# A change to a kernel

A Trainium2 kernel in raw Bass. Each change is traced through the code before it is run; then its result is given, and at the end why.

## The inputs

From the reference program:

~~~python
kernel_name = 'mk_adj_resnorm_d2_adj_r2_f76ee5'
~~~

The reference program's inputs, by name, type and shape:

~~~text
x: float32 [16, 512, 128]
adj: float32 [16, 512, 512]
nodemask: float32 [16, 512]
L0_gnn_weight: float32 [5, 128, 128]
L0_gnn_w_ih: float32 [384, 128]
L0_gnn_w_hh: float32 [384, 128]
L0_gnn_b_ih: float32 [384]
L0_gnn_b_hh: float32 [384]
L1_gnn_W1: float32 [5, 128, 256]
L1_gnn_b1: float32 [5, 256]
L1_gnn_W2: float32 [5, 256, 128]
L1_gnn_b2: float32 [5, 128]
L1_gnn_fusion_w: float32 [5]
~~~

## The kernel

This version passes the check below. Parts that the changes do not touch are left out, as marked.

~~~python
from contextlib import ExitStack
from math import e as EULER
import concourse.bass as bass
from concourse import mybir
ALU = mybir.AluOpType
ACT = mybir.ActivationFunctionType
AX_X = mybir.AxisListType.X
F32 = mybir.dt.float32
F16 = mybir.dt.float16
F8 = mybir.dt.float8e4
U32 = mybir.dt.uint32
P = 128
B, N, D = 16, 512, 128
L = 5
NI = N // P
K = B * L
GROUPS = [list(range(25)), [0, 1, 2, 3, 4, 5, 6, 7, 8], [0, 9, 10, 11, 12, 13, 14],
          [6, 7, 8, 12, 13, 14], [3, 4, 5, 9, 10, 11]]
G = len(GROUPS)
HID = 256
NH = HID // P
Q = 4
S = P // Q
NC = B // Q
EPS = 1e-5
WARM_UP = 6
WSCALE = 1024.0
# ... lines 28 to 43 left out
STEP_OF = {(g, l): t for t, (g, l) in enumerate(zip(GRAPH, LAYER))}
FIRST = [STEP_OF[b, 0] for b in range(B)]
FINAL = [STEP_OF[b, L - 1] for b in range(B)]
PREV = [STEP_OF[g, l - 1] if l else None for g, l in zip(GRAPH, LAYER)]
BY_DMA = 10
SPLIT = [l < L - 1 or g < BY_DMA for g, l in zip(GRAPH, LAYER)]
KEPT = [sum(SPLIT[:t + 1]) for t in range(K)]
TURNED = [3 if b < BY_DMA else 1 for b in range(B)]
SCALED = [t + (3 if b < BY_DMA else 2) for b, t in enumerate(TURNED)]
NEW_LAYER = [LAYER.index(l) for l in range(L)]
assert len(GRAPH) == K and FIRST == sorted(FIRST) and FINAL == sorted(FINAL)
# ... lines 55 to 57 left out
LOAD_X_AT = {4: 2, 5: 3, 6: 9, 7: 15, 8: 25, 9: 28, 10: 34, 11: 37, 12: 44, 13: 46, 14: 48, 15: 51}
assert all(k > CAST_AT.get(b - 3, 0) + 1 for b, k in LOAD_A_AT.items())
assert all(k > FIRST[b - 3] - 3 for b, k in LOAD_X_AT.items())
assert all(FIRST[b] >= k + 3 for b, k in CAST_AT.items())
TAIL = NC - 1
# ... lines 63 to 69 stand in the diff
BATCH_EA = {n: i + 1 for i, n in enumerate(("selt", "A01", "A2", "B0a", "B0b", "B1a", "B1b", "Sa", "Sb",
                                            "Ta", "Tb", "Db"))}
BATCH_GP = {n: i + 1 for i, n in enumerate(("zero", "sel", "ge", "le", "br", "bda", "row"))}
EARLY = K - 2
E0 = Q * TAIL
ROWS_OF = [S if max(m) >= S // 2 else S // 2 for m in GROUPS]
BIAS_ROW = len(GROUPS[0])
assert BIAS_ROW < S
assert ROWS_OF == [S] + [S // 2] * (G - 1)
COL = [sum(Q * r for r in ROWS_OF[:g]) for g in range(G + 1)]
def batch_stage(k, half):
    for name, at in BATCH_AT.items():
# ... lines 82 to 84 left out
def runs_of(members):
    runs = []
    for m in members:
        if runs and runs[-1][-1] == m - 1:
            runs[-1].append(m)
        else:
            runs.append([m])
    return runs
def graph_net_kernel(nc, x, adj, nodemask, weight, w_ih, w_hh, b_ih, b_hh, W1, b1, W2, b2, fusion_w, out):
    ctx = ExitStack()
    with ctx:
        def sb(name, shape, dt):
            return ctx.enter_context(nc.sbuf_tensor(name, shape, dt))
        def pb(name, shape):
            return ctx.enter_context(nc.psum_tensor(name, shape, F32))
        def sem(name):
            return ctx.enter_context(nc.semaphore(name))
        A8 = sb("A8", [P, B, NI, N], F8)
        HT = sb("HT", [P, B, 2, N], F16)
        H = sb("H", [P, B, N], F32)
        AS = sb("AS", [P, 3, NI, N], F32)
# ... lines 106 to 108 left out
        AG = sb("AG", [P, 2, 2, N], F16)
        Y = sb("Y", [P, 4, NI, D], F32)
        YM = sb("YM", [P, NI, D], F32)
        R = sb("R", [P, N], F32)
        Z = sb("Z", [P, N], F32)
        T = sb("T", [P, N], F32)
        ZH = sb("ZH", [P, N], F32)
# ... lines 116 to 119 left out
        IDF = sb("IDF", [P, P], F32)
        I32 = sb("I32", [P, S], F32)
        rows_m, rows_i, rows_h, rows_1 = 0, B * NI, B * NI + 3, B * NI + 6
        ROWS = sb("ROWS", [rows_1 + G * NH, P], F32)
        COLS = sb("COLS", [P, rows_1 + G * NH], F32)
        MASK = COLS[:, 0:rows_i].rearrange("p (b i) -> p b i", b=B)
        BI = COLS[:, rows_i:rows_h]
        BH = COLS[:, rows_h:rows_1]
        B1 = COLS[:, rows_1:].rearrange("p (g j) -> p g j", g=G)
        ST = sb("ST", [P, NI, 6], F32)
        ZST = sb("ZST", [P, 6], F32)
        ZSTB = sb("ZSTB", [P, TAIL, 6], F32)
# ... lines 132 to 138 stand in the diff
        X1 = sb("X1", [P, NC, D], F32)
        CM = sb("CM", [P, G, S], F32)
        CMT = sb("CMT", [P, G, S], F32)
        FW = sb("FW", [P, G], F32)
        FX = sb("FX", [P, G], F32)
# ... lines 144 to 155 left out
        scr = BD[:, :, :, :, :].rearrange("p g c q s -> p (g c q s)")
# ... lines 157 to 162 left out
        y_flat = Y[:, :, :, :].rearrange("p s i d -> p (s i d)")
        y_end = G * NC * S
# ... lines 165 to 167 left out
        AMF = y_flat[:, 0:y_end].rearrange("p (x m) -> p x m", m=S)
# ... lines 169 to 175 left out
        pF = pb("pF", [P, N])
        pC = pb("pC", [P, N])
        pA2 = pb("pA2", [P, 2, N])
# ... lines 179 to 186 left out
        AGE = as_flat[:, 7 * D:8 * D].bitcast(F16).rearrange("p (h q n) -> p h q n", h=2, q=Q)
        HP = as_flat[:, 8 * D:9 * D].rearrange("p (q n) -> p q n", q=Q)
# ... lines 189 to 196 left out
        BDD = as_part(4080, TAIL * P).rearrange("p (c x) -> p c x", c=TAIL)
        SELT = as_part(4464, P)
        BDA = as_part(2928, TAIL * WIDE).rearrange("p (c x) -> p c x", c=TAIL)
        SEL = as_part(720, P)
        GM = as_part(848, PACK)
        BR = as_part(976, PACK)
        RDB = as_part(0, TAIL * D)
        def packed(t, g):
            return t[:, :, SLOT[g - 1]:SLOT[g]]
# ... lines 206 to 211 stand in the diff
        AGC = pC[:, 0:S]
        ld_x = [sem(f"ld_x{i}") for i in range(3)]
        ld_xr = [sem(f"ld_xr{i}") for i in range(3)]
        ld_a = [sem(f"ld_a{i}") for i in range(3)]
        ld_a0 = [sem(f"ld_a0_{i}") for i in range(NI)]
# ... lines 217 to 277 left out
        f_mm = sem("f_mm")
        f_ym = sem("f_ym")
        f_y = sem("f_y")
        f_st = sem("f_st")
        f_mv = sem("f_mv")
# ... lines 283 to 288 stand in the diff
        c_mm = sem("c_mm")
        c_ea = sem("c_ea")
        g_mm = sem("g_mm")
        g_ea = sem("g_ea")
        g_gp = sem("g_gp")
# ... lines 294 to 320 left out
        def _(sp):
# ... lines 322 to 343 left out
            def turn_back(b):
                sp.wait_ge(h_lo, KEPT[FINAL[b]])
# ... lines 346 to 351 left out
            def store_y(b):
                sp.wait_ge(f_on, b + 1)
                if E0 <= b < B - 2:
                    sp.wait_ge(f_dn, b - E0 + 1)
                if b >= B - 2:
                    sp.wait_ge(f_dv, b - B + 3)
                sp.dma_start(out[b, S:P, :], Y[S:P, b % 4, 0, :]).then_inc(st_y[b % 4], 16)
                sp.dma_start(out[b, P:N, :].rearrange("(i p) d -> p i d", p=P),
                             Y[:, b % 4, 1:NI, :]).then_inc(st_y[b % 4], 16)
            def store_z(c):
                sp.wait_ge(g_zo, 1)
                sp.dma_start(out[Q * c:Q * c + Q, 0:S, :], FUB[:, c, :]).then_inc(st_z, 16)
# ... lines 364 to 394 left out
        def _(pool):
# ... lines 396 to 409 left out
            def natural_lo(t):
                b = GRAPH[t]
                pool.wait_ge(nat_hi, b + 1)
                g_.tensor_tensor(NAT[:, t % 2, 1, :, :], XS[:, b % 3, :, :], NAT[:, t % 2, 0, :, :],
                                 ALU.subtract).then_inc(nat_lo, 1)
            def first_state(t):
# ... lines 416 to 421 left out
                g_.tensor_tensor(H[:, b, :], HT[:, b, 0, :], HT[:, b, 1, :], ALU.add).then_inc(hm, 1)
            def kept_share(k):
# ... lines 424 to 429 left out
                g_.tensor_tensor(ZH[:, :], Z[:, :], H[:, b, :], ALU.mult).then_inc(zh_p, 1)
            def halves(b):
# ... lines 432 to 434 left out
                g_.tensor_tensor(YM[:, :, :], y_halves(b)[:, 0], y_halves(b)[:, 1], ALU.add).then_inc(f_sum, 1)
            def state_lo(k):
                b = GRAPH[k]
                pool.wait_ge(h_hi, KEPT[k])
                g_.tensor_tensor(HT[:, b, 1, :], H[:, b, :], HT[:, b, 0, :], ALU.subtract).then_inc(h_lo, 1)
            def residual(b):
                pool.wait_ge(f_ym, b + 1)
                if b >= 4:
                    pool.wait_ge(st_y[b % 4], 32 * (b // 4))
                pool.wait_ge(ld_xr[b % 3], 16 * (b // 3 + 1))
                g_.tensor_tensor(Y[:, b % 4, :, :], YM[:, :, :], XR[:, b % 3, :, :], ALU.add).then_inc(f_y, 1)
            def inverse_root(b):
# ... lines 447 to 453 stand in the diff
                g_.tensor_tensor(RS[:, 4 + TAIL, 0:1], VE[:, 4 + TAIL, 0:1], NHALF[:, 0:1], ALU.pow).then_inc(z_p, 1)
            def inverse_roots_batch():
                pool.wait_ge(g_z, 3)
                g_.tensor_tensor(RS[:, 4:4 + TAIL, 0], VE[:, 4:4 + TAIL, 0], NHALF[:, 0:TAIL], ALU.pow).then_inc(g_rs, 1)
            def prepare_batch(k):
                at = [sum(len(m) for m in GROUPS[1:g]) for g in range(1, G + 1)]
# ... lines 460 to 467 left out
                elif k == 56:
                    for g in range(1, G):
                        n, j = len(GROUPS[g]), 0
                        dst = SEL[:, SLOT[g - 1]:SLOT[g]].rearrange("p (q j) -> p q j", q=Q)
                        src = IDF[:, :].rearrange("p (q n) -> p q n", q=Q)
                        for run in runs_of(GROUPS[g]):
                            last = g_.tensor_copy(dst[:, :, j:j + len(run)], src[:, :, run[0]:run[-1] + 1])
                            j += len(run)
# ... lines 476 to 487 stand in the diff
                        rows = BD[:, 0, 0:TAIL, :, 0:len(GROUPS[0])].rearrange("p c q n -> p (c q) n")
                        g_.tensor_scalar(rows, rows, IDF[:, BIAS_ROW:BIAS_ROW + 1], None, ALU.add).then_inc(g_gp, 1)
                elif k == 57:
                    for g in range(1, G):
                        part = GM[:, SLOT[g - 1]:SLOT[g]]
                        last = g_.affine_select(out=part, in_=part, compare_op=ALU.is_ge, fill=0.0, base=-SLOT[g - 1],
                                                pattern=[[0, SLOT[g] - SLOT[g - 1]]], channel_multiplier=1)
                    last.then_inc(g_gp, 1)
                    pool.wait_ge(g_gp, BATCH_GP["ge"])
                    for g in range(1, G):
                        part = GM[:, SLOT[g - 1]:SLOT[g]]
                        last = g_.affine_select(out=part, in_=part, compare_op=ALU.is_ge, fill=0.0, base=SLOT[g] - 1,
                                                pattern=[[0, SLOT[g] - SLOT[g - 1]]], channel_multiplier=-1)
                    last.then_inc(g_gp, 1)
                    for g in range(1, G):
                        part = BR[:, SLOT[g - 1]:SLOT[g]]
                        last = g_.affine_select(out=part, in_=part, compare_op=ALU.not_equal, fill=1.0,
                                                base=-(PACK + g - 1), pattern=[[0, SLOT[g] - SLOT[g - 1]]],
                                                channel_multiplier=1)
                    last.then_inc(g_gp, 1)
            def early_messages(k):
                g_.tensor_copy(HP[:, GRAPH[k] - E0, :], H[:, GRAPH[k], 0:S])
                if k == K - 2:
                    g_.tensor_copy(HP[:, Q - 1, :], H[:, B - 1, 0:S])
                pool.wait_ge(ag_lo, k + 1)
                g_.tensor_copy(AGE[:, :, GRAPH[k] - E0, :], AG[:, k % 2, :, 0:S]).then_inc(e_ag, 1)
            def early_share():
                pool.wait_ge(e_z, 1)
                g_.tensor_tensor(ZHE.rearrange("p (q n) -> p q n", q=Q), ZE.rearrange("p (q n) -> p q n", q=Q),
                                 HP, ALU.mult).then_inc(e_zh, 1)
            def early_root():
                pool.wait_ge(e_var, 3)
                g_.tensor_tensor(RS[:, 4 + TAIL, 1:2], VE[:, 4 + TAIL, 1:2], NHALF[:, 0:1], ALU.pow).then_inc(e_rs, 1)
            def normalise(b, blocks):
                w = b % 4
                pool.wait_ge(f_nb, b + 1)
# ... lines 524 to 528 left out
            def link(ins):
                links[0] += 1
                ins.then_inc(bd_p, 1)
                pool.wait_ge(bd_p, links[0])
            def prepare(k):
                if k == 6:
                    pool.wait_ge(fw_x, 1)
                    g_.tensor_tensor(FW[:, :], EC[:, :], FX[:, :], ALU.pow).then_inc(fw_p, 1)
# ... lines 537 to 540 left out
                elif 8 <= k < 8 + G:
                    g = k - 8
                    if g == 0:
                        pool.wait_ge(ld_c, 16 * Q)
# ... lines 545 to 548 left out
                elif k == 13:
                    pool.wait_ge(cols_v, 2)
                    ins = g_.tensor_tensor(AMF, AMF, I32[:, None, :].to_broadcast([P, G * NC, S]), ALU.add)
                    ins.then_inc(am_p, 1)
# ... lines 553 to 558 left out
                elif 24 <= k < 24 + G:
# ... lines 560 to 562 left out
                    g_.tensor_scalar(W2S[:, g, :, :].rearrange("p j e -> p (j e)"),
                                     W2S[:, g, :, :].rearrange("p j e -> p (j e)"),
                                     FW[:, g:g + 1], None, ALU.mult).then_inc(w2_p, 1)
# ... lines 566 to 624 left out
        def _(pe):
# ... lines 626 to 704 left out
            def early_aggregate():
                pe.wait_ge(turn[(K - 1) % 2], 16 * ((K - 1) // 2))
                pe.wait_ge(g_fu, 2)
                for i in range(NI):
                    for h in range(2):
                        last = mm(AGC, NAT[:, (K - 1) % 2, h, i, :], A8[:, B - 1, i, 0:S],
                                  start=(h == 0 and i == 0), stop=(h == 1 and i == NI - 1))
                last.then_inc(e_ac, 1)
            def early_gates():
                ht = [HT[:, E0:E0 + Q, h, 0:S] for h in range(2)]
# ... lines 715 to 717 left out
                banks = [t.rearrange("p (q n) -> p q n", q=Q) for t in (pRE, pHNE, pZE, pINE)]
# ... lines 719 to 722 left out
                pe.wait_ge(e_ag, Q - 1)
# ... lines 724 to 729 left out
                product(banks[3], wc, 2, ag, True, True).then_inc(e_mm, 1)
            def early_back():
                pe.wait_ge(e_h, 2)
                tr(pA2[:, 0, 0:P], HE, IDF[:, :]).then_inc(e_tr, 1)
            def back(b):
# ... lines 735 to 740 stand in the diff
                    pe.wait_ge(t_v, K)
                elif b > BY_DMA:
                    pe.wait_ge(f_ym, b)
                for i in range(NI):
                    last = tr(BACK_BANKS[b][:, i * P:(i + 1) * P], H[:, b, i * P:(i + 1) * P], IDF[:, :])
                last.then_inc(f_mm, 1)
            def conv_a(c, bank):
                pe.wait_ge(ag_lo, K)
                pe.wait_ge(e_x, 1)
                mm(bank[:, 0:COL[1]], X1[:, c, :], BD[:, 0, c, :, :], start=True, stop=True)
                mm(bank[:, COL[1]:COL[G]].rearrange("p (g q n) -> p g q n", g=G - 1, q=Q), X1[:, c, :],
                   BD[:, 1:G, c, :, 0:S // 2], start=True, stop=True).then_inc(c_mm, 1)
# ... lines 753 to 765 left out
            def conv_d(c, groups, bank, biased=False):
                for j, g in enumerate(groups):
                    last = mm(bank[:, j * P:(j + 1) * P], BD[:, g, c, :, :].rearrange("p q n -> p (q n)"), S2[:, g, :],
# ... lines 769 to 778 left out
            wide = [t[:, 0:TAIL * P].rearrange("p (c x) -> p c x", c=TAIL) for t in (pC, pF)]
            short = pF[:, 0:TAIL * PACK].rearrange("p (c x) -> p c x", c=TAIL)
            def batch(stage):
                if stage == "prep":
                    pe.wait_ge(g_gp, BATCH_GP["bda"])
                    pe.wait_ge(ld_g, 64)
                    tr(pC[:, 0:P], SEL, IDF[:, :])
# ... lines 786 to 799 stand in the diff
                    h = int(stage[1])
                    pe.wait_ge(g_ea, BATCH_EA["B0a" if h else "A2"])
                    mm(wide[0], W1S[:, 0, h * P:(h + 1) * P], YTB[:, :, 0:P], start=True, stop=True).then_inc(g_mm, 1)
                    if h == 0:
                        pe.wait_ge(f_ym, E0)
# ... lines 805 to 810 left out
                elif stage == "S":
# ... lines 812 to 822 left out
                elif stage == "T":
# ... lines 824 to 839 left out
                elif stage == "sum":
                    pe.wait_ge(g_ea, BATCH_EA["Db"])
                    mm(pF[:, 0:TAIL * D], SELT, RDB, start=True, stop=True).then_inc(g_mm, 1)
# ... lines 843 to 911 left out
            pe.wait_ge(f_ym, B - 1)
# ... lines 913 to 925 left out
        def _(act):
            fn = nc.scalar.activation
# ... lines 928 to 932 left out
            def load_weights(k):
                if k == 3:
                    act.dma_start(FW[:, :], fusion_w.partition_broadcast(P)).then_inc(ld_f, 16)
                if 4 <= k < 4 + Q:
                    q = k - 4
                    act.dma_start(AB[S * q:S * q + S, :, :],
                                  adj.rearrange("(c q) n m -> q n c m", q=Q)[q, 0:S, :, 0:S]).then_inc(ld_c, 16)
# ... lines 940 to 947 left out
                if k == EARLY - 12:
                    act.wait_ge(a_cast, 2 * (B - 1))
                    act.dma_start(XE, x[E0:E0 + Q, 0:S, :]).then_inc(ld_e, 16)
# ... lines 951 to 960 left out
            def natural_hi(t):
# ... lines 962 to 967 left out
                fn(NAT[:, t % 2, 0, :, :], XS[:, b % 3, :, :], ACT.Copy).then_inc(nat_hi, 1)
            def transposed_hi(t, bank):
                act.wait_ge(x_t, t + 1)
                fn(HT[:, t, 0, :], bank[:, :], ACT.Copy).then_inc(x_hi, 1)
            def merged_hi(l, bank):
                act.wait_ge(wc_mm, l + 1)
                fn(WC[:, l, 0, :, :].rearrange("p g d -> p (g d)"), bank[:, 0:3 * D], ACT.Copy,
                   scale=WSCALE).then_inc(wc_hi, 1)
            def aggregated_hi(k):
# ... lines 977 to 979 left out
                fn(AG[:, k % 2, 0, :], pA2[:, k % 2, :], ACT.Copy).then_inc(ag_hi, 1)
            def state_hi(k):
                act.wait_ge(h_v, k + 1)
                fn(HT[:, GRAPH[k], 0, :], H[:, GRAPH[k], :], ACT.Copy).then_inc(h_hi, 1)
            def reset_gate(k):
# ... lines 985 to 987 left out
                fn(R[:, :], pR[:, :], ACT.Sigmoid, bias=BRZ[:, 0:1], scale=UNSCALE).then_inc(sig_r, 1)
            def update_gate(k):
# ... lines 990 to 993 left out
                fn(Z[:, :], pZ[:, :], ACT.Sigmoid, bias=BRZ[:, 1:2], scale=UNSCALE).then_inc(sig_z, 1)
            def new_gate(k):
                act.wait_ge(u_v, k + 1)
                fn(pIN[:, :], T[:, :], ACT.Tanh, bias=BI[:, 2:3], scale=UNSCALE).then_inc(n_a, 1)
            def masked(b):
                act.wait_ge(f_mm, b - BY_DMA + 1)
                act.wait_ge(f_y, b)
                for i in range(NI):
                    last = fn(YM[:, i, :], BACK_BANKS[b][:, i * P:(i + 1) * P], ACT.Copy, scale=MASK[:, b, i:i + 1])
                last.then_inc(f_ym, 1)
            def early_hi():
                act.wait_ge(e_ac, 1)
                fn(AGE[:, 0, Q - 1, :], AGC, ACT.Copy).then_inc(e_hi, 1)
            def early_gate(out, bank, bias, done):
                act.wait_ge(e_mm, 1)
                fn(out, bank, ACT.Sigmoid, bias=bias, scale=UNSCALE).then_inc(done, 1)
            def early_new():
                act.wait_ge(e_t, 2)
                fn(pINE, TE, ACT.Tanh, bias=BI[:, 2:3], scale=UNSCALE).then_inc(e_n, 1)
# ... lines 1013 to 1018 stand in the diff
                last.then_inc(f_on, 1)
            def read_a(c, bank):
                act.wait_ge(c_mm, 1)
                fn(YT[:, :], bank[:, 0:COL[G]], ACT.Copy).then_inc(c_ea, 1)
            def read_b(c, h, bank):
                act.wait_ge(c_mm, 2 + h)
                if h == 0:
                    act.wait_ge(zero_p, 1)
                for g in range(G):
                    last = fn(H1[:, h, g, :].rearrange("p (q n) -> p q n", n=S)[:, :, 0:ROWS_OF[g]],
                              bank[:, COL[g]:COL[g + 1]].rearrange("p (q n) -> p q n", q=Q), ACT.Relu,
                              bias=B1[:, g, h:h + 1])
                last.then_inc(c_ea, 1)
            wide = [t[:, 0:TAIL * P].rearrange("p (c x) -> p c x", c=TAIL) for t in (pC, pF)]
            short = pF[:, 0:TAIL * PACK].rearrange("p (c x) -> p c x", c=TAIL)
            def batch(stage):
                if stage == "prep":
                    act.wait_ge(g_mm, BATCH_MM["selt"])
                    fn(SELT, pC[:, 0:P], ACT.Copy).then_inc(g_ea, 1)
                elif stage == "A01":
                    act.wait_ge(g_mm, BATCH_MM["A01"])
                    fn(YTB[:, 0:2, :].rearrange("p c x -> p (c x)"), pC[:, 0:2 * WIDE], ACT.Copy).then_inc(g_ea, 1)
                elif stage == "A2":
                    act.wait_ge(g_mm, BATCH_MM["A2"])
                    fn(YTB[:, 2, :], pC[:, 0:WIDE], ACT.Copy).then_inc(g_ea, 1)
                elif stage in ("B0", "B1"):
# ... lines 1045 to 1047 left out
                    fn(H1B[:, h, :, 0:P], wide[0], ACT.Relu, bias=B1[:, 0, h:h + 1]).then_inc(g_ea, 1)
# ... lines 1049 to 1052 left out
                elif stage == "S":
# ... lines 1054 to 1056 left out
                    fn(STB[:, :, 0:P].rearrange("p c (q n) -> p c q n", q=Q)[:, :, :, 0:n],
                       wide[0].rearrange("p c (q n) -> p c q n", q=Q)[:, :, :, 0:n], ACT.Copy).then_inc(g_ea, 1)
                    act.wait_ge(g_mm, BATCH_MM["Sb"])
                    fn(STB[:, :, P:WIDE], short, ACT.Copy).then_inc(g_ea, 1)
                elif stage == "T":
                    for j, name in enumerate(("Ta", "Tb")):
                        act.wait_ge(g_mm, BATCH_MM[name])
                        fn(S2B[:, :, j, :], wide[j], ACT.Copy).then_inc(g_ea, 1)
                elif stage == "D":
                    act.wait_ge(g_mm, BATCH_MM["Db"])
                    fn(RDB, pF[:, 0:TAIL * D], ACT.Relu).then_inc(g_ea, 1)
            act.dma_start(XS[:, 0, :, :], x[0, :, :].rearrange("(i p) d -> p i d", p=P)).then_inc(ld_x[0], 16)
            for row, src in ((rows_i, b_ih.rearrange("(g p) -> g p", p=P)),
# ... lines 1070 to 1072 left out
                act.dma_start(ROWS[row:row + src.shape[0], :], src).then_inc(ld_r, 16)
# ... lines 1074 to 1078 left out
            fn(WH[:, 0, :, :].rearrange("p g d -> p (g d)"), pA2[:, 1, 0:3 * D], ACT.Copy,
               scale=WSCALE).then_inc(wh_hi, 1)
            act.wait_ge(wi_t, 1)
            fn(WT, pIN[:, :], ACT.Copy).then_inc(wi_v, 1)
# ... lines 1083 to 1085 left out
            transposed_hi(1, pF)
# ... lines 1087 to 1093 left out
            for k in range(1, K):
# ... lines 1095 to 1099 left out
                for b in range(B):
                    if b >= 4 and k == LOAD_A_AT[b]:
                        load_a(b)
                    if b >= 4 and k == LOAD_X_AT[b]:
                        load_x(b)
                    if k == FINAL[b]:
                        load_xr(b)
# ... lines 1107 to 1113 stand in the diff
                if 3 <= k < L + 2:
                    merged_hi(k - 2, pF if (k - 2) % 2 else pC)
                if at := batch_stage(k, 1):
                    batch(at)
                if k == EARLY - 1:
# ... lines 1119 to 1125 left out
                if EARLY - 1 <= k <= EARLY:
                    masked(E0 + k - EARLY + 1)
# ... lines 1128 to 1137 left out
            normalise(E0, range(2, NI))
            normalise(E0 + 1, range(2))
# ... lines 1140 to 1152 left out
            act.dma_start(out[E0:B, 0:S, :], ZO[:, :]).then_inc(st_z, 16)
        @block.vector
        def _(dve):
            v = nc.vector
            links = [0]
            def link(ins):
                links[0] += 1
                ins.then_inc(chain, 1)
                dve.wait_ge(chain, links[0])
            def transposed_lo(t, bank):
                dve.wait_ge(x_hi, t + 1)
                v.tensor_tensor(HT[:, t, 1, :], bank[:, :], HT[:, t, 0, :], ALU.subtract).then_inc(x_lo, 1)
# ... lines 1165 to 1170 left out
            def cast_first(i):
                dve.wait_ge(ld_a0[i], 16)
                ins = v.tensor_scalar(A8[:, 0, i, :], AS[:, 0, i, :], 0.0, None, ALU.not_equal, saturate=False)
                ins.then_inc(a0_cast, 1)
# ... lines 1175 to 1179 left out
            def aggregated_lo(k):
                dve.wait_ge(ag_hi, k + 1)
                v.tensor_tensor(AG[:, k % 2, 1, :], pA2[:, k % 2, :], AG[:, k % 2, 0, :],
                                ALU.subtract).then_inc(ag_lo, 1)
            def candidate(k):
                dve.wait_ge(sig_r, k + 1)
                v.scalar_tensor_tensor(out=T[:, :], in0=pHN[:, :], scalar=BHN[:, 0:1], in1=R[:, :],
                                       op0=ALU.add, op1=ALU.mult).then_inc(t_v, 1)
                dve.wait_ge(t_v, k + 1)
                dve.wait_ge(in_mm, k + 1)
                v.tensor_tensor(T[:, :], pIN[:, :], T[:, :], ALU.add).then_inc(u_v, 1)
            def new_state(k):
                dve.wait_ge(n_a, k + 1)
                v.scalar_tensor_tensor(out=pIN[:, :], in0=Z[:, :], scalar=1.0, in1=pIN[:, :],
                                       op0=ALU.subtract, op1=ALU.mult).then_inc(e_v, 1)
                dve.wait_ge(e_v, k + 1)
                dve.wait_ge(zh_p, k + 1)
                v.tensor_tensor(H[:, GRAPH[k], :], ZH[:, :], pIN[:, :], ALU.subtract).then_inc(h_v, 1)
            def early_lo():
                dve.wait_ge(e_hi, 1)
                v.tensor_tensor(AGE[:, 1, Q - 1, :], AGC, AGE[:, 0, Q - 1, :], ALU.subtract).then_inc(e_lo, 1)
            def early_candidate():
                dve.wait_ge(e_r, 1)
                dve.wait_ge(e_mm, 2)
                v.scalar_tensor_tensor(out=TE, in0=pHNE, scalar=BHN[:, 0:1], in1=RE,
                                       op0=ALU.add, op1=ALU.mult).then_inc(e_t, 1)
                dve.wait_ge(e_t, 1)
                v.tensor_tensor(TE, pINE, TE, ALU.add).then_inc(e_t, 1)
            def early_state():
                dve.wait_ge(e_n, 1)
                v.scalar_tensor_tensor(out=pINE, in0=ZE, scalar=1.0, in1=pINE,
                                       op0=ALU.subtract, op1=ALU.mult).then_inc(e_h, 1)
                dve.wait_ge(e_h, 1)
                dve.wait_ge(e_zh, 1)
                v.tensor_tensor(HE, ZHE, pINE, ALU.subtract).then_inc(e_h, 1)
            def early_stats():
                dve.wait_ge(e_tr, 1)
                dve.wait_ge(ld_e, 16)
                v.scalar_tensor_tensor(out=YE, in0=pA2[:, 0, 0:P], scalar=ME, in1=XE,
                                       op0=ALU.mult, op1=ALU.add).then_inc(e_y, 1)
# ... lines 1220 to 1222 left out
                v.bn_aggr(MV[:, 4 + TAIL, 1, :], ZST[:, :]).then_inc(e_var, 1)
                dve.wait_ge(e_var, 2)
                v.tensor_scalar(VE[:, 4 + TAIL, 1:2], MV[:, 4 + TAIL, 1:2, 1], EPS, None, ALU.add).then_inc(e_var, 1)
            def early_x():
                dve.wait_ge(e_rs, 1)
                v.tensor_scalar(X1[:, TAIL, :], YE, MV[:, 4 + TAIL, 1, 0:1], RS[:, 4 + TAIL, 1:2],
                                ALU.subtract, ALU.mult).then_inc(e_x, 1)
# ... lines 1230 to 1241 stand in the diff
                    last = v.bn_stats(ST[:, i, :], Y[:, b % 4, i, :])
                last.then_inc(f_st, 1)
# ... lines 1244 to 1252 stand in the diff
            def stats(b):
                if b > 0:
                    dve.wait_ge(f_mv, b)
# ... lines 1256 to 1271 stand in the diff
                    last = v.tensor_scalar(Y[:, w, i, :], Y[:, w, i, :], MV[:, w, i, 0:1], RS[:, w, i:i + 1],
                                           ALU.subtract, ALU.mult)
                last.then_inc(f_dv, 1)
            def masked_residual(b):
                dve.wait_ge(f_mm, b - BY_DMA + 1)
                dve.wait_ge(st_y[b % 4], 32 * (b // 4))
                dve.wait_ge(ld_xr[b % 3], 16 * (b // 3 + 1))
                for i in range(NI):
                    last = v.scalar_tensor_tensor(out=Y[:, b % 4, i, :], in0=BACK_BANKS[b][:, i * P:(i + 1) * P],
                                                  scalar=MASK[:, b, i:i + 1], in1=XR[:, b % 3, i, :],
                                                  op0=ALU.mult, op1=ALU.add)
                last.then_inc(f_y, 1)
            def softmax_shift():
                dve.wait_ge(ld_f, 16)
                link(v.tensor_reduce(FS[:, 1:2], FW[:, :], AX_X, ALU.max))
                v.tensor_scalar(FX[:, :], FW[:, :], FS[:, 1:2], None, ALU.subtract).then_inc(fw_x, 1)
            def softmax_scale():
                dve.wait_ge(fw_p, 1)
                link(v.tensor_reduce(FS[:, 2:3], FW[:, :], AX_X, ALU.add))
                link(v.reciprocal(FS[:, 0:1], FS[:, 2:3]))
                link(v.tensor_scalar(FW[:, :], FW[:, :], FS[:, 0:1], None, ALU.mult))
            def sum_degrees():
                dve.wait_ge(am_p, 1)
                link(v.tensor_reduce(DG[0], AMF, AX_X, ALU.add))
                link(v.tensor_scalar(DG[2], DG[0], 0.0, None, ALU.is_equal))
                v.tensor_tensor(DG[0], DG[0], DG[2], ALU.add)
                link(v.tensor_scalar(DG[1], DG[2], -1.0, 1.0, ALU.mult, ALU.add))
                link(v.transpose(CMT[:, :, :].bitcast(U32).rearrange("p g s -> p (g s)"),
                                 CM[:, :, :].bitcast(U32).rearrange("p g s -> p (g s)")))
                v.tensor_tensor(DG[2].rearrange("p (g c) -> p g c", g=G), DG[1].rearrange("p (g c) -> p g c", g=G),
                                CMT[:, :, 0:1].to_broadcast([P, G, NC]), ALU.mult).then_inc(deg_v, 1)
            def transpose_adjacency():
# ... lines 1304 to 1306 left out
                link(v.tensor_tensor(MS[:, :], FW[:, :], CMT[:, :, 0], ALU.mult))
            def scale_biases():
                dve.wait_ge(ld_g, 64)
                for g in range(G):
                    last = v.tensor_scalar(B2S[:, g, :], B2S[:, g, :], MS[:, g:g + 1], None, ALU.mult)
                last.then_inc(b2_v, 1)
                dve.wait_ge(b2_v, 1)
            def prepare(k):
# ... lines 1315 to 1317 left out
                if 3 <= k < L + 2:
                    merged_lo(k - 2, pF if (k - 2) % 2 else pC)
                if k == 3:
                    for q in range(Q):
                        v.tensor_copy(ONE[S * q:S * q + S, 1:2], MASK[0:S, E0 + q, 0:1])
                    for q in range(Q):
                        last = v.tensor_copy(I32[S * q:S * q + S, :], IDF[S * q:S * q + S, S * q:S * q + S])
                    last.then_inc(cols_v, 1)
                elif k == 5:
# ... lines 1327 to 1332 stand in the diff
                    transpose_adjacency()
                elif k == 18:
                    scale_biases()
            wide = [t[:, 0:TAIL * P].rearrange("p (c x) -> p c x", c=TAIL) for t in (pC, pF)]
            def batch_matrices():
                dve.wait_ge(g_mm, BATCH_MM["bdd"])
                dve.wait_ge(g_gp, BATCH_GP["br"])
                blocks = BDD[:, :, 0:PACK]
                v.tensor_tensor(blocks, pF[:, 0:TAIL * PACK].rearrange("p (c x) -> p c x", c=TAIL),
                                GM[:, None, :].to_broadcast([P, TAIL, PACK]), ALU.mult)
                v.tensor_scalar(STB[:, :, BIAS_ROW], pC[:, P:P + 1].to_broadcast([P, TAIL]), FW[:, 0:1], None, ALU.mult)
                link(v.tensor_tensor(STB[:, :, WIDE:WIDE + G - 1],
                                     pC[:, None, P + 1:P + G].to_broadcast([P, TAIL, G - 1]),
                                     FW[:, None, 1:G].to_broadcast([P, TAIL, G - 1]), ALU.mult))
                v.tensor_tensor(blocks, blocks, BR[:, None, :].to_broadcast([P, TAIL, PACK]), ALU.add).then_inc(g_dv, 1)
            def batch_first():
                dve.wait_ge(g_mm, BATCH_MM["Da"])
                v.scalar_tensor_tensor(out=FUB[:, :, :], in0=wide[0], scalar=0.0, in1=X1[:, 0:TAIL, :],
                                       op0=ALU.max, op1=ALU.add).then_inc(g_fu, 1)
            def batch_sum():
                dve.wait_ge(g_mm, BATCH_MM["sum"])
                dve.wait_ge(g_fu, 1)
                v.tensor_tensor(FUB[:, :, :], wide[1], FUB[:, :, :], ALU.add).then_inc(g_fu, 1)
# ... lines 1356 to 1364 left out
                v.tensor_scalar(VE[:, 4:4 + TAIL, 0], MV[:, 4:4 + TAIL, 0, 1], EPS, None, ALU.add).then_inc(g_z, 1)
# ... lines 1366 to 1371 left out
            def stats_z():
# ... lines 1373 to 1375 left out
                v.bn_aggr(MV[:, 4 + TAIL, 0, :], ZST[:, :]).then_inc(z_v, 1)
                dve.wait_ge(z_v, 2)
                v.tensor_scalar(VE[:, 4 + TAIL, 0:1], MV[:, 4 + TAIL, 0:1, 1], EPS, None, ALU.add).then_inc(z_v, 1)
            def normalise_z():
                dve.wait_ge(z_p, 1)
                v.tensor_scalar(ZO[:, :], FUT, MV[:, 4 + TAIL, 0, 0:1], RS[:, 4 + TAIL, 0:1],
                                ALU.subtract, ALU.mult).then_inc(z_o, 1)
# ... lines 1383 to 1393 left out
            v.tensor_scalar(BHN[:, :], BH[:, 2:3], WSCALE, None, ALU.mult).then_inc(cols_v, 1)
# ... lines 1395 to 1400 left out
            for k in range(1, K):
# ... lines 1402 to 1413 left out
                if k == EARLY:
                    early_stats()
                    dve.wait_ge(f_mv, E0)
                    stats_of_rows(E0)
                    early_x()
                if k == EARLY + 1:
                    stats(E0 + 1)
                for b in range(B):
                    if b >= 4 and k == CAST_AT[b] + 1:
                        cast_half(b, 1)
                    if k == FINAL[b] + TURNED[b] + 2 and b < BY_DMA:
# ... lines 1425 to 1433 left out
                if k == BATCH_AT["prep"][0]:
                    batch_matrices()
                if k == BATCH_AT["D"][0]:
                    batch_first()
                if k == BATCH_AT["sum"][0]:
                    batch_sum()
                if k == BATCH_AT["sum"][0] + 1:
                    batch_normalise()
                for b in range(B):
                    if k == FINAL[b] + TURNED[b] and b < E0:
                        masked(b)
                    if k == FINAL[b] + TURNED[b] + 1 and b < E0:
                        if b < BY_DMA:
# ... lines 1447 to 1454 stand in the diff
                    variances(E0)
                prepare(k)
            masked(B - 2)
            new_state(K - 1)
            scales(B - 4)
            scales(B - 3)
# ... lines 1461 to 1463 left out
            scales(B - 2)
            normalise(B - 2, range(2, NI))
            stats_z()
            scales(B - 1)
# ... lines 1468 to 1471 left out
def kernel(**inputs):
# ... lines 1473 to 1481 left out
    args.append(nc.dram_tensor("out_dram", (B, N, D), F32, kind="ExternalOutput").ap())
# ... lines 1483 to 1485 left out
~~~

## The check

Each version is built for the chip and then run in the instruction-level simulator with its race detector on. The run must end, and the outputs must be finite and agree with the reference within bounds. A version can fail by a data race, a semaphore race, a deadlock, NaN or inf, wrong values, a read of memory that it has not written, or a refusal by the build. The simulator fills memory that was never written with NaN and refuses most reads of bytes that still belong to an earlier tile.

## Change 1, to the kernel above

~~~diff
--- before.py
+++ after.py
@@ -63,7 +63,7 @@
 SLOT = [Q * sum(len(m) for m in GROUPS[1:g]) for g in range(1, G + 1)]
 PACK = SLOT[-1]
 WIDE = P + PACK
-BATCH_AT = {"prep": (63, 0), "A01": (65, 0), "A2": (71, 1), "B0": (72, 0), "B1": (72, 1), "S": (73, 0),
+BATCH_AT = {"prep": (62, 0), "A01": (64, 0), "A2": (70, 1), "B0": (72, 0), "B1": (72, 1), "S": (73, 0),
             "T": (73, 1), "D": (74, 0), "sum": (75, 0)}
 BATCH_MM = {n: i + 1 for i, n in enumerate(("selt", "bdd", "A01", "A2", "B0a", "B0b", "B1a", "B1b", "Sa", "Sb",
                                             "Ta", "Tb", "Da", "Db", "sum"))}
@@ -132,7 +132,7 @@
         MV = sb("MV", [P, 4 + NC, NI, 2], F32)
         VE = sb("VE", [P, 4 + NC, NI + 1], F32)
         RS = sb("RS", [P, 4 + NC, NI + 1], F32)
-        NB = sb("NB", [P, 4, NI], F32)
+        NB = sb("NB", [P, 4, NI + 1], F32)
         NHALF = sb("NHALF", [P, G * NC], F32)
         ONE = sb("ONE", [P, 2], F32)
         BD = sb("BD", [P, G, NC, Q, S], F32)
@@ -206,6 +206,7 @@
         pRE, pZE = [pC[:, i * P:(i + 1) * P] for i in range(2)]
         pHNE, pINE = [pA2[:, 0, i * P:(i + 1) * P] for i in range(2)]
         LAST_BANKS = [pA2[:, 1, :], pC, pA2[:, 0, :], pC, pA2[:, 1, :], pR, pZ]
+        MASKP = pF[:, N - B * NI:N].rearrange("p (b i) -> p b i", b=B)
         LAST_PARTS = [slice(0, 3), slice(3, G)]
         FUT = pF[:, 0:D]
         BACK_BANKS = [pF] * (B - 1) + [pHN]
@@ -283,6 +284,8 @@
         f_var = sem("f_var")
         f_rs = sem("f_rs")
         f_nb = sem("f_nb")
+        f_sc = sem("f_sc")
+        f_x1 = sem("f_x1")
         f_on = sem("f_on")
         f_dn = sem("f_dn")
         f_dv = sem("f_dv")
@@ -447,7 +450,19 @@
                 w = b % 4
                 if b >= 4:
                     pool.wait_ge(f_on, b - 3)
-                pool.wait_ge(f_var, b + 1)
+                if b < E0:
+                    pool.wait_ge(f_mv, b + 1)
+                    g_.tensor_scalar(VE[:, w, 0:NI], MV[:, w, :, 1], 1.0 + EPS, EPS * EPS, ALU.mult, ALU.add)
+                    g_.tensor_scalar(VE[:, w, NI:NI + 1], MV[:, w, 0:1, 1], EPS, None, ALU.add).then_inc(f_sc, 1)
+                    pool.wait_ge(f_sc, 3 * b + 1)
+                    g_.tensor_tensor(RS[:, w, :], VE[:, w, :], NHALF[:, 0:NI + 1], ALU.pow).then_inc(f_sc, 1)
+                    pool.wait_ge(f_sc, 3 * b + 2)
+                    g_.tensor_tensor(VE[:, w, 0:NI], MV[:, w, :, 0], RS[:, w, 0:NI], ALU.mult)
+                    g_.tensor_tensor(VE[:, w, NI:NI + 1], MV[:, w, 0:1, 0], RS[:, w, NI:NI + 1], ALU.mult).then_inc(f_sc, 1)
+                    pool.wait_ge(f_sc, 3 * b + 3)
+                    g_.tensor_scalar(NB[:, w, :], VE[:, w, :], -1.0, None, ALU.mult).then_inc(f_nb, 1)
+                    return
+                pool.wait_ge(f_var, b - E0 + 1)
                 g_.tensor_tensor(RS[:, w, :], VE[:, w, :], NHALF[:, 0:NI + 1], ALU.pow).then_inc(f_rs, 1)
             def inverse_root_z():
                 pool.wait_ge(z_v, 3)
@@ -476,12 +491,13 @@
                     last.then_inc(g_gp, 1)
                 elif k == 58:
                     g_.tensor_copy(BDA[:, :, 0:P].rearrange("p c (q n) -> p c q n", q=Q), BD[:, 0, 0:TAIL, :, :])
-                elif 59 <= k < 59 + G - 1:
-                    g, j = k - 58, 0
-                    dst = BDA[:, :, P + SLOT[g - 1]:P + SLOT[g]].rearrange("p c (q j) -> p c q j", q=Q)
-                    for run in runs_of(GROUPS[g]):
-                        last = g_.tensor_copy(dst[:, :, :, j:j + len(run)], BD[:, g, 0:TAIL, :, run[0]:run[-1] + 1])
-                        j += len(run)
+                elif 59 <= k < 61:
+                    for g in ((1, 2), (3, 4))[k - 59]:
+                        j = 0
+                        dst = BDA[:, :, P + SLOT[g - 1]:P + SLOT[g]].rearrange("p c (q j) -> p c q j", q=Q)
+                        for run in runs_of(GROUPS[g]):
+                            last = g_.tensor_copy(dst[:, :, :, j:j + len(run)], BD[:, g, 0:TAIL, :, run[0]:run[-1] + 1])
+                            j += len(run)
                     if g == G - 1:
                         last.then_inc(g_gp, 1)
                         pool.wait_ge(g_gp, BATCH_GP["bda"])
@@ -735,6 +751,7 @@
                 pe.wait_ge(h_v, FINAL[b] + 1)
                 if b == BY_DMA:
                     pe.wait_ge(g_dv, 1)
+                    pe.wait_ge(f_ym, BY_DMA)
                 if b == E0:
                     pe.wait_ge(g_fu, 2)
                 if b == B - 1:
@@ -786,14 +803,14 @@
                     tr(pC[:, P:P + G], ROWS[0:G, :], IDF[0:G, 0:G]).then_inc(g_mm, 1)
                     mm(short, SEL, BDA[:, :, P:WIDE], start=True, stop=True).then_inc(g_mm, 1)
                 elif stage == "A01":
-                    pe.wait_ge(f_nb, 2 * Q)
+                    pe.wait_ge(f_x1, 2 * Q)
                     pe.wait_ge(g_ea, BATCH_EA["selt"])
                     pe.wait_ge(g_dv, 1)
                     for c in range(2):
                         last = mm(pC[:, c * WIDE:(c + 1) * WIDE], X1[:, c, :], BDA[:, c, :], start=True, stop=True)
                     last.then_inc(g_mm, 1)
                 elif stage == "A2":
-                    pe.wait_ge(f_nb, TAIL * Q)
+                    pe.wait_ge(f_x1, TAIL * Q)
                     pe.wait_ge(g_ea, BATCH_EA["A01"])
                     mm(pC[:, 0:WIDE], X1[:, 2, :], BDA[:, 2, :], start=True, stop=True).then_inc(g_mm, 1)
                 elif stage in ("B0", "B1"):
@@ -1013,6 +1030,10 @@
             def normalise(b, blocks=range(NI)):
                 w = b % 4
                 act.wait_ge(f_nb, b + 1)
+                if b < E0:
+                    n = b % Q
+                    fn(X1[S * n:S * n + S, b // Q, :], Y[0:S, w, 0, :], ACT.Identity,
+                       bias=NB[0:S, w, NI:NI + 1], scale=RS[0:S, w, NI:NI + 1]).then_inc(f_x1, 1)
                 for i in blocks:
                     last = fn(Y[:, w, i, :], Y[:, w, i, :], ACT.Identity,
                               bias=NB[:, w, i:i + 1], scale=RS[:, w, i:i + 1])
@@ -1107,7 +1128,7 @@
                 if at := batch_stage(k, 0):
                     batch(at)
                 for b in range(B):
-                    if k == FINAL[b] + SCALED[b] + 1:
+                    if k == FINAL[b] + SCALED[b] and b < E0:
                         normalise(b)
                 if SPLIT[k - 1]:
                     state_hi(k - 1)
@@ -1230,12 +1251,13 @@
             def masked(b):
                 if b < BY_DMA:
                     dve.wait_ge(f_sum, b + 1)
-                    src = YM[:, :, :]
+                    src, mask = YM[:, :, :], MASKP
                 else:
+                    mask = MASK
                     dve.wait_ge(f_mm, b - BY_DMA + 1)
                     dve.wait_ge(f_y, b)
                     src = BACK_BANKS[b][:, :].rearrange("p (i d) -> p i d", i=NI)
-                v.tensor_tensor(YM[:, :, :], src, MASK[:, b, :].unsqueeze(2).to_broadcast([P, NI, D]), ALU.mult).then_inc(f_ym, 1)
+                v.tensor_tensor(YM[:, :, :], src, mask[:, b, :].unsqueeze(2).to_broadcast([P, NI, D]), ALU.mult).then_inc(f_ym, 1)
             def stats_of_rows(b):
                 dve.wait_ge(f_y, b + 1)
                 for i in range(NI):
@@ -1244,9 +1266,13 @@
             def variances(b):
                 w = b % 4
                 dve.wait_ge(f_st, b + 1)
+                if b >= 4:
+                    dve.wait_ge(f_nb, b - 3)
                 for i in range(NI):
                     last = v.bn_aggr(MV[:, w, i, :], ST[:, i, :])
                 last.then_inc(f_mv, 1)
+                if b < E0:
+                    return
                 dve.wait_ge(f_mv, b + 1)
                 v.tensor_scalar(VE[:, w, 0:NI], MV[:, w, :, 1], 1.0 + EPS, EPS * EPS, ALU.mult, ALU.add)
                 v.tensor_scalar(VE[:, w, NI:NI + 1], MV[:, w, 0:1, 1], EPS, None, ALU.add).then_inc(f_var, 1)
@@ -1256,16 +1282,10 @@
                 stats_of_rows(b)
                 variances(b)
             def scales(b):
-                w, n = b % 4, b % Q
-                dve.wait_ge(f_rs, b + 1)
-                ins = v.scalar_tensor_tensor(out=NB[:, w, :], in0=MV[:, w, :, 0], scalar=-1.0, in1=RS[:, w, 0:NI],
-                                             op0=ALU.mult, op1=ALU.mult)
-                if b >= E0:
-                    ins.then_inc(f_nb, 1)
-                    return
-                v.tensor_scalar(X1[S * n:S * n + S, b // Q, :], Y[0:S, w, 0, :],
-                                MV[0:S, w, 0, 0:1], RS[0:S, w, NI:NI + 1],
-                                ALU.subtract, ALU.mult).then_inc(f_nb, 1)
+                w = b % 4
+                dve.wait_ge(f_rs, b - E0 + 1)
+                v.scalar_tensor_tensor(out=NB[:, w, 0:NI], in0=MV[:, w, :, 0], scalar=-1.0, in1=RS[:, w, 0:NI],
+                                       op0=ALU.mult, op1=ALU.mult).then_inc(f_nb, 1)
             def normalise(b, blocks):
                 w = b % 4
                 for i in blocks:
@@ -1327,6 +1347,8 @@
                     softmax_shift()
                 elif k == 8:
                     softmax_scale()
+                elif k == 9:
+                    v.tensor_copy(MASKP, MASK)
                 elif k == 14:
                     sum_degrees()
                 elif k == 17:
@@ -1447,8 +1469,6 @@
                             stats_of_rows(b)
                         else:
                             stats(b)
-                    if k == FINAL[b] + SCALED[b] and b < E0:
-                        scales(b)
                 if k == EARLY - 1:
                     early_candidate()
                 if k == EARLY:
~~~

### Trace

**Step 1, hunks in order.**
- `BATCH_AT`: prep moves 63→62, A01 65→64, A2 71→70.
- `NB` grows from NI to NI+1 columns (16 more bytes per partition).
- `MASKP` names columns 448:512 of bank `pF`.
- Semaphores `f_sc` and `f_x1` are new.
- `inverse_root`: for b < 12 Pool now makes VE, RS and NB itself. `f_var` is counted from E0.
- `prepare_batch`: BDA groups are copied two per step, at k = 59 and 60.
- PE `back`: one more wait, `f_ym >= BY_DMA`, at b = 10.
- PE A01/A2 wait on `f_x1` instead of `f_nb`.
- ACT `normalise` writes X1 for b < 12, and its loop call comes one step earlier.
- DVE `masked`: mask comes from `MASKP` for b < 10.
- DVE `variances`: new `f_nb` wait, early return for b < 12.
- DVE `scales`: only b >= 12 remains; its loop call goes.
- DVE `prepare` k = 9 copies MASK into `MASKP`.

**Step 2, batch copies.** B=16, Q=4, NC=4, TAIL=3, E0=12. Group sizes 9, 7, 6, 6 give SLOT 0, 36, 64, 88, 112; PACK=112, WIDE=240. At k=59 the loop leaves g=2, so `if g == G - 1` is false. At k=60 it leaves g=4 and `last` is the last run of group 4. One "bda" increment results, after groups 1 to 4, and the order of `g_gp` names is kept. `pe.wait_ge(g_gp, BATCH_GP["bda"])` guards prep at 62 as it did at 63. The BDA region was already being written at k=58, so these copies claim nothing new.

**Step 3, Pool arithmetic.** For b=0: wait `f_mv>=1`; two VE writes, the second incrementing `f_sc` to 1; wait 1; pow into RS, 2; wait 2; VE = mean·RS, 3; wait 3; NB = −VE, `f_nb` 1. For b=5 the waits are 16, 17, 18, after 15 earlier increments; for b=11 they are 34, 35, 36. All increments come from Pool. Do the unsignalled first VE halves race with the later reads? They precede the signalled instruction on the same queue, and Pool waits for that instruction's `f_sc` increment before the later reads, which covers them too. Every operand is SBUF, so Pool's lack of a PSUM port is not touched. NHALF has 20 columns, five are read.

**Step 4, slot reuse.** MV slot w is rewritten by `variances(b)` after `dve.wait_ge(f_nb, b - 3)`. For b=4 that is 1, Pool's final increment for b=0, later than its MV reads. For b=12 it is 9, which also covers Pool's last read of VE slot 0 (b=8) before DVE writes it. RS and NB are read by ACT; Pool waits `f_on >= b-3` first, so b=4 waits for normalise(0). For b=12 that wait precedes `f_rs`, and `scales(12)` waits `f_rs >= 1` before writing NB. These reuses are ordered.

**Step 5, mixed increments of f_nb.** Pool gives 12 and DVE gives 13 to 16. Could DVE's first come before Pool's twelfth? `scales(12)` waits `f_rs>=1`, raised by Pool's inverse_root(12), behind inverse_root(11) in that FIFO. No. `f_var` and `f_rs` start at 1 for b=12 in both writer and waiter: `b - E0 + 1`.

**Step 6, X1 on ACT.** For b=7: n=3, output partitions 96:128 of X1[:,1]; input, bias and scale all start at partition 0. Input Y[0:32, 3, 0] is read before the in-place normalise on the same strict FIFO, and NB column NI is written by the `NB[:, w, :]` instruction. X1 = RS·y − mean·RS, the old value up to rounding. Each b < 12 increments `f_x1` once; A01 waits 8, A2 waits 12. `batch_first` reads X1 after "Da", downstream of both. Y's next writer needs the store, which needs `f_on`, later than the X1 read. ACT calls for b >= 12 in the loop: FINAL[12]+SCALED+1 would be about 80, past the loop's last k, 79, assuming the early path's finals at 76 to 79; the tail has its own calls.

**Step 7, MASKP contents.** Who overwrites 448:512 between k=9 and masked(9)? Merged products use `0:3*D` = 0:384, finished at k=6. `short` is 0:336, `wide[1]` 0:384. A `start=True` matmul clears bits over the bank, not bytes, by the Trainium skill's PSUM page, so MASKP survives prep. `back(10)` covers all 512 columns; `pe.wait_ge(f_ym, BY_DMA)` holds it until ten masked() have completed. B0's `short` comes after f_ym 12. MASK itself is read by DVE at k=3, well before the copy at k=9. In masked() YM is SBUF and MASKP is the one PSUM tensor input, which is legal; for b >= 10 the mask is SBUF and the source PSUM.

**Step 8, bank collision at prep.** Can PE's `mm(short, ...)` into pF meet a DVE read of MASKP? masked() in DVE iteration 62 and later follows `batch_matrices`, which waits for "bdd". Reads in iteration 61 or before must be finished by PE's own per-step dependence on DVE results. PE's batch position and its step waits are left out. That PE reaches step 62 only after DVE has finished its tail of 61 is not shown, so this one stays open, with a small window.

**Step 9, new waits as cycles.** `back(10)` holds PE until masked(9), run by DVE at FINAL[9]+3. GRAPH is left out; masked() must run in b order, so FINAL[9]+3 <= FINAL[10]+1. In the tight case of equality the position of back() within PE's step would decide; that line is not printed. ACT's normalise, now at SCALED, waits Pool's inverse_root. DVE's `variances` for b < 10 runs at TURNED+2, one step before SCALED; for b = 10, 11 `stats` runs at TURNED+1, again one step before. The remaining link is Pool's call of inverse_root, left out; if it stood behind `state_lo(k-1)` of the same step, ACT's later `state_hi(k-1)` would close a ring. Nothing printed shows that placement. `variances(b)` waiting for inverse_root(b−4) looks back four graphs and adds no ring.

**Step 10, A01 earlier.** PE at 64 waits X1 of b=7, normalised at FINAL[7]+6. The old wait at 65 had DVE's scales(7) at that same step number. Both move by one together, so the slack is preserved.

**Step 11, weighing.** No printed line gives a definite fault. Open are the prep/MASKP bank overlap and two step placements, both dependent on unseen lines. The riskiest new access is the MASKP read in pF, closed against overwriting by `pe.wait_ge(f_ym, BY_DMA)`. A pass is forecast; a deadlock through the placement of normalise or back(10) ranks next, then a bank conflict at prep.

Verdict before the run: it passes the check (chance of passing: 66 in 100).

### Result

The version failed with a data race.

~~~text
RaceCondition: Single-core race (core 0)
WRITE(Y) without proper synchronization with prior op READ(Y) which is Activation instruction #209, but this WRITE is only synchronized with Activation instructions through #204.
Prior Instruction I-4666 : ACT Activation wait:S[f_nb]>=1 out=[dt.float32@X1_set:[[512, 32], [1, 128]]] in=[dt.float32@Y_set:[[2048, 32], [1, 128]], dt.float32@NB_set+4:[[20, 32], [1, 1]], dt.float32@RS_set+4:[[40, 32], [1, 1]], 0] func=ActivationFunctionType.Identity  update:S[f_x1]++1
Current Instruction I-4667 : ACT Activation out=[dt.float32@Y_set:[[2048, 128], [1, 128]]] in=[dt.float32@Y_set:[[2048, 128], [1, 128]], dt.float32@NB_set:[[20, 128], [1, 1]], dt.float32@RS_set:[[40, 128], [1, 1]], 0] func=ActivationFunctionType.Identity 
~~~

## Trying a fix

The message names two neighbouring ACT instructions in normalise. I-4666, Activation #209, is the new `fn(X1[...], Y[0:S, w, 0, :], ...)`: it waits for `f_nb` at 1, so b = 0, and raises `f_x1`. I-4667 is block i = 0 of the loop, which overwrites `Y[:, w, i, :]` in place, its first 32 partitions included, yet is ordered only behind Activations through #204. Queue order, on which step 6 leaned, does not order that write after the read. The added X1 instruction set this off: `f_x1` is awaited by PE only. A repair must make ACT wait until the X1 read has completed. Every graph below E0 raises `f_x1` once, in order, so the count is b + 1. Waiting right after that instruction covers all blocks; no other printed ACT line repeats the slip.

~~~diff
--- before.py
+++ after.py
@@ -1035,4 +1035,5 @@
                     fn(X1[S * n:S * n + S, b // Q, :], Y[0:S, w, 0, :], ACT.Identity,
                        bias=NB[0:S, w, NI:NI + 1], scale=RS[0:S, w, NI:NI + 1]).then_inc(f_x1, 1)
+                    act.wait_ge(f_x1, b + 1)
                 for i in blocks:
                     last = fn(Y[:, w, i, :], Y[:, w, i, :], ACT.Identity,
~~~

The wait for `f_x1` at b + 1 is met only by the X1 instruction just issued, so the in-place write follows its read. The counts stay 1 to 12, and PE's waits for 8 and 12 are unchanged. ACT waits for its own earlier instruction, which adds no ring. Faults the first one may have hidden are a deadlock from the earlier normalise calls at b = 10 or 11, and the `pF` overlap at prep; both rest on left-out lines, so a pass is likely but not sure. Chance of passing: 76 in 100.

The patched version passed the check.

The run confirms that the wait closes the reported pair and that nothing hidden behind it fails in the simulator; the patched version was not run on a chip. The patch cures the fault and keeps the X1 move to ACT. Only block 0 overwrites the bytes that the X1 read takes, so blocks 1 to 3 need no such wait; they have it because they stand behind block 0. The pass does not prove each remaining hunk alone.

## Why change 1 failed

The message sets the deciding rule: order on ACT's own queue does not count as synchronisation. In the passing kernel the DVE instruction in `scales` that read Y for X1 raised `f_nb`, so `act.wait_ge(f_nb, b + 1)` covered that read. Harm on a chip is unclear: the Trainium skill's ScalarE page says back-to-back ACTIVATEs overlap by about 93 ns, and its PSUM page calls the queue strict FIFO, so the two start in order but can be in flight together.

The trace in hindsight. Step 6 went wrong. It had exactly this pair and closed it with "is read before the in-place normalise on the same strict FIFO". That takes issue order for completion order. Its sentence "Y's next writer needs the store" is false too: the next writer is block 0 of that same `normalise`, which needs no store. The printed code also showed the habit of waiting within one engine: `link(ins)` on DVE, and Pool's `pool.wait_ge(f_sc, 3 * b + 1)` after its own increment.

Step 10 is also false. DVE wrote X1 of b = 7 at FINAL[7]+6, and ACT now writes it at that same number, while A01 moves from 65 to 64. The slack shrinks by one step; it is not preserved. Step 11's "No printed line gives a definite fault" falls with step 6, since both `fn` calls were printed with no wait between them.

The bank overlap left open in step 8 and the placements feared in step 9 stand unchanged in the patched version, whose only change is in ACT's `normalise`; the simulator did not report them there.

To carry over. When a read moves onto the engine that next overwrites the same bytes, check what the removed cross-engine semaphore ordered, and look for a completion wait between the read and the overwrite instead of relying on queue order.
